# A change to a kernel

A Trainium2 kernel in Tile for eight cores. Each change is traced through the code before it is run; then its result is given, and at the end why.

## The inputs

From the reference program:

~~~python
kernel_name = 'mk_cond_seq_d1_seqx_r2_8b4419'
_drawn_inputs = setup_float32
def setup_float32(seed: int=0):
    np.random.seed(seed)
    _w = jnp.asarray
    def _rec_inputs():
        import jax
        import jax.numpy as jnp
        _rk = jax.random.key(0)
        x = -0.0003929 + 0.9999 * jax.random.normal(jax.random.fold_in(_rk, 1), (4, 1024, 512), jnp.float32)
        _lenS = 1024 - jax.random.randint(jax.random.fold_in(_rk, 7), (4,), 0, max(1, 1024 // 4) + 1, jnp.int32)
        _lenS2 = 1024 - jax.random.randint(jax.random.fold_in(_rk, 8), (4,), 0, max(1, 1024 // 4) + 1, jnp.int32)
        cond_256 = -0.0209273 + 1.04763 * jax.random.normal(jax.random.fold_in(_rk, 11), (4, 128), jnp.float32)
        return (x, cond_256)
    x, cond_256 = _rec_inputs()
    def _L0_cond_setup():
        import jax, jax.numpy as jnp
        import numpy as np
        EPS = 1e-06
        def act_quant(x):
            scale = 127.0 / jnp.clip(jnp.max(jnp.abs(x), axis=-1, keepdims=True), 1e-05, None)
            return jnp.clip(jnp.round(x * scale), -128.0, 127.0) / scale
        def weight_quant(w):
            scale = 1.0 / jnp.clip(jnp.mean(jnp.abs(w)), 1e-05, None)
            return jnp.clip(jnp.round(w * scale), -1.0, 1.0) / scale
        key = jax.random.key(0)
        k0, k1, k2, k3, k4 = jax.random.split(key, 5)
        B, S, D, FF, C = (4, 2048, 512, 2048, 128)
        return {'x': jax.random.normal(k0, (B, S, D), jnp.float32), 'cond': jax.random.normal(k1, (B, C), jnp.float32), 'norm_w': jax.random.normal(k2, (D, C), jnp.float32) * 0.02, 'up_w': jax.random.normal(k3, (2 * FF, D), jnp.float32) * 0.02, 'down_w': jax.random.normal(k4, (D, FF), jnp.float32) * 0.02}
    _L0_cond_all = _L0_cond_setup()
    _L0_cond_in = {k: v for k, v in _L0_cond_all.items() if k in ('norm_w', 'up_w', 'down_w')}
    del _L0_cond_all
    return {'x': x, 'cond_256': cond_256, 'L0_cond_norm_w': _L0_cond_in['norm_w'], 'L0_cond_up_w': _L0_cond_in['up_w'], 'L0_cond_down_w': _L0_cond_in['down_w']}
def setup_float32(seed=0):
    import zlib
    import numpy as np
    out = dict(_drawn_inputs(seed))
    spreads = {}
    factors = {}
    for name, (base, spread) in spreads.items():
        noise = np.random.default_rng([zlib.crc32(name.encode()), seed]).standard_normal(out[name].shape)
        drawn = base * np.exp(spread * noise) if base else spread * noise
        out[name] = jnp.asarray(drawn.astype(out[name].dtype))
    for name, factor in factors.items():
        out[name] = (out[name] * factor).astype(out[name].dtype)
    return out
def setup_inputs():
    return {k: jnp.asarray(v).astype(jnp.bfloat16) for k, v in setup_float32(0).items()}
~~~

## The kernel

This version passes the check below.

~~~python
import concourse.bass as bass
from concourse import mybir
from concourse.libnrt import PhysicalAddress, logical_to_physical_core_id
from concourse.replica_groups import get_dma_mask_from_physical
from concourse.masks import make_identity
ACT = mybir.ActivationFunctionType
ALU = mybir.AluOpType
BF16 = mybir.dt.bfloat16
F32 = mybir.dt.float32
I8 = mybir.dt.int8
U16 = mybir.dt.uint16
X = mybir.AxisListType.X
D = 512
FF = 2048
T = 512
KD = D // 128
NV = FF // 128
NT = T // 128
SPLIT = 12
EPS = 1e-6
def input_shard_spec():
    return {
        "x": (("core_a", "core_b"), "hbm", None),
        "cond_256": (("core_a", "core_b"), None),
    }
def kernel(tc, ins, outs):
    nc = tc.nc
    x = ins["x"][:, :, :].flatten_outer_dims()
    cond, nw, up, dn = ins["cond_256"], ins["L0_cond_norm_w"], ins["L0_cond_up_w"], ins["L0_cond_down_w"]
    out = outs[0][:, :, :].flatten_outer_dims()
    from contextlib import ExitStack
    with ExitStack() as es:
        cst = es.enter_context(tc.tile_pool(name="cst", bufs=1))
        wk = es.enter_context(tc.tile_pool(name="wk", bufs=3))
        pu = es.enter_context(tc.tile_pool(name="pu", bufs=2, space=bass.MemoryType.PSUM))
        pm = es.enter_context(tc.tile_pool(name="pm", bufs=2, space=bass.MemoryType.PSUM))
        xs = []
        for t in range(NT):
            xt = cst.tile([128, D], BF16, name=f"x{t}")
            nc.scalar.dma_start(out=xt[:], in_=x[t * 128:(t + 1) * 128, :])
            xs.append(xt)
        condb = cst.tile([128, 128], BF16, name="condb")
        nc.gpsimd.dma_start(out=condb[:], in_=cond[0:1, :].to_broadcast([128, 128]))
        nws = cst.tile([128, KD, 128], BF16, name="nws")
        nc.gpsimd.dma_start(out=nws[:], in_=nw[:, :].rearrange("(k p) c -> p k c", p=128))
        wv, wg = {}, {}
        def load_up(v0, n):
            a = cst.tile([128, KD, n * 128], BF16, name=f"wv{v0}")
            b = cst.tile([128, KD, n * 128], BF16, name=f"wg{v0}")
            nc.sync.dma_start_transpose(out=a[:], in_=up[v0 * 128:(v0 + n) * 128, :])
            nc.sync.dma_start_transpose(out=b[:], in_=up[FF + v0 * 128:FF + (v0 + n) * 128, :])
            for i in range(n):
                wv[v0 + i] = (a, i)
                wg[v0 + i] = (b, i)
        load_up(0, 1)
        load_up(1, 1)
        for v0 in range(2, NV, 2):
            load_up(v0, 2)
        dT = []
        for c in range(4):
            d = cst.tile([128, 4, D], BF16, name=f"dT{c}")
            nc.sync.dma_start_transpose(out=d[:], in_=dn[:, c * 512:(c + 1) * 512])
            dT.append(d)
        identf = cst.tile([128, 128], F32, name="identf")
        make_identity(nc, identf[:])
        ident = cst.tile([128, 128], BF16, name="ident")
        nc.vector.tensor_copy(ident[:], identf[:])
        ones = cst.tile([128, 128], F32, name="ones")
        nc.vector.memset(ones[:], 1.0)
        sc = cst.tile([128, KD], F32, name="sc")
        scp = cst.tile([128, KD, 128], F32, name="scp")
        nc.vector.tensor_tensor(out=scp[:], in0=nws[:], in1=condb[:].unsqueeze(1).to_broadcast([128, KD, 128]), op=ALU.mult)
        nc.vector.tensor_reduce(out=sc[:], in_=scp[:], axis=X, op=ALU.add)
        nc.vector.tensor_scalar(out=sc[:], in0=sc[:], scalar1=1.0, scalar2=None, op0=ALU.add)
        hT = cst.tile([128, KD, T], BF16, name="hT")
        epst = cst.tile([128, 1], F32, name="epst")
        nc.vector.memset(epst[:], EPS)
        for t in range(NT):
            sq = wk.tile([128, D], BF16, name="sq")
            ss = wk.tile([128, 1], F32, name="ss")
            nc.scalar.activation(out=sq[:], in_=xs[t][:], func=ACT.Square, accum_out=ss[:])
            std = wk.tile([128, 1], F32, name="std")
            nc.scalar.activation(out=std[:], in_=ss[:], func=ACT.Sqrt, bias=epst[:], scale=1.0 / D)
            rs = wk.tile([128, 1], F32, name="rs")
            nc.vector.reciprocal(out=rs[:], in_=std[:])
            xn = wk.tile([128, D], BF16, name="xn")
            nc.vector.tensor_scalar(out=xn[:], in0=xs[t][:], scalar1=rs[:], scalar2=None, op0=ALU.mult)
            pt = pm.tile([128, KD, 128], BF16, name="m")
            for k in range(KD):
                nc.tensor.transpose(pt[:, k, :], xn[:, k * 128:(k + 1) * 128], ident[:])
            for k in range(KD):
                nc.vector.tensor_scalar(out=hT[:, k, t * 128:(t + 1) * 128], in0=pt[:, k, :], scalar1=sc[:, k:k + 1], scalar2=None, op0=ALU.mult)
        acc = cst.tile([128, T], BF16, name="acc")
        nc.vector.memset(acc[:], 0.0)
        hs = {}
        def up_tile(v, lo, n):
            pv = pu.tile([128, 512], F32, name="pv")
            pg = pu.tile([128, 512], F32, name="pg")
            for dst, (w, i) in ((pg, wg[v]), (pv, wv[v])):
                for k in range(KD):
                    nc.tensor.matmul(dst[:, :n], lhsT=w[:, k, i * 128:(i + 1) * 128], rhs=hT[:, k, lo:lo + n], start=k == 0, stop=k == KD - 1)
            g = wk.tile([128, 512], BF16, name="g")
            nc.scalar.activation(out=g[:, :n], in_=pg[:, :n], func=ACT.Gelu)
            if v not in hs:
                hs[v] = cst.tile([128, T], BF16, name=f"h{v}")
            h = hs[v]
            nc.vector.tensor_tensor(out=h[:, lo:lo + n], in0=pv[:, :n], in1=g[:, :n], op=ALU.mult)
            ha = wk.tile([128, 512], BF16, name="ha")
            nc.vector.tensor_scalar(out=ha[:, :n].bitcast(U16), in0=h[:, lo:lo + n].bitcast(U16), scalar1=0x7FFF, scalar2=None, op0=ALU.bitwise_and)
            nc.vector.tensor_tensor(out=acc[:, lo:lo + n], in0=ha[:, :n], in1=acc[:, lo:lo + n], op=ALU.max)
        for v in range(SPLIT):
            up_tile(v, 0, 512)
        wsum = cst.tile([128, 4], F32, name="wsum")
        for c in range(4):
            junk = wk.tile([128, 4 * D], BF16, name="junk", bufs=1)
            nc.scalar.activation(out=junk[:], in_=dT[c][:].rearrange("p a b -> p (a b)"), func=ACT.Abs, accum_out=wsum[:, c:c + 1])
        wtot = cst.tile([128, 1], F32, name="wtot")
        nc.vector.tensor_reduce(out=wtot[:], in_=wsum[:], axis=X, op=ALU.add)
        pw = pm.tile([128, 1], F32, name="m")
        nc.tensor.matmul(pw[:], lhsT=ones[:], rhs=wtot[:], start=True, stop=True)
        wmean = cst.tile([128, 1], F32, name="wmean")
        nc.vector.tensor_scalar(out=wmean[:], in0=pw[:], scalar1=1.0 / (D * FF), scalar2=1e-5, op0=ALU.mult, op1=ALU.max)
        thr = cst.tile([128, 2], F32, name="thr")
        nc.vector.tensor_scalar(out=thr[:, 0:1], in0=wmean[:], scalar1=0.5, scalar2=None, op0=ALU.mult)
        nc.vector.tensor_scalar(out=thr[:, 1:2], in0=wmean[:], scalar1=-0.5, scalar2=None, op0=ALU.mult)
        wq = []
        for c in range(4):
            q = cst.tile([128, 4, D], BF16, name=f"wq{c}")
            a = wk.tile([128, 4 * D], BF16, name="wa", bufs=2)
            src = dT[c][:].rearrange("p a b -> p (a b)")
            nc.vector.tensor_scalar(out=a[:], in0=src, scalar1=thr[:, 0:1], scalar2=None, op0=ALU.is_gt)
            nc.vector.scalar_tensor_tensor(out=q[:].rearrange("p a b -> p (a b)"), in0=src, scalar=thr[:, 1:2], in1=a[:], op0=ALU.is_lt, op1=ALU.subtract)
            wq.append(q)
        sB = {}
        inv = {}
        def scales(gi):
            lo = gi * 256
            pt = pm.tile([128, 2, 128], BF16, name="m")
            for j in range(2):
                nc.tensor.transpose(pt[:, j, :], acc[:, lo + j * 128:lo + (j + 1) * 128], ident[:])
            am = cst.tile([128, 2], F32, name=f"am{gi}")
            nc.vector.tensor_reduce(out=am[:], in_=pt[:], axis=X, op=ALU.max)
            nc.vector.tensor_scalar(out=am[:], in0=am[:], scalar1=1e-5, scalar2=None, op0=ALU.max)
            rc = cst.tile([128, 2], F32, name=f"rc{gi}")
            nc.vector.reciprocal(out=rc[:], in_=am[:])
            dg = cst.tile([128, 2, 128], F32, name=f"dg{gi}")
            for j in range(2):
                nc.vector.tensor_scalar(out=dg[:, j, :], in0=identf[:], scalar1=rc[:, j:j + 1], scalar2=127.0, op0=ALU.mult, op1=ALU.mult)
            iv = cst.tile([128, 2], F32, name=f"iv{gi}")
            nc.vector.tensor_scalar(out=iv[:], in0=am[:], scalar1=wmean[:], scalar2=-1.0 / 127.0, op0=ALU.mult, op1=ALU.mult)
            inv[gi] = iv
            pb = pm.tile([128, 256], F32, name="m")
            for j in range(2):
                nc.tensor.matmul(pb[:, j * 128:(j + 1) * 128], lhsT=ones[:], rhs=dg[:, j, :], start=True, stop=True)
            s = cst.tile([128, 256], F32, name=f"sB{gi}")
            nc.scalar.copy(out=s[:], in_=pb[:])
            sB[gi] = s
        qT = {}
        def quant(gi, v0):
            lo = gi * 256
            qi = wk.tile([128, 2, 256], I8, name="qi")
            q = cst.tile([128, 2, 256], BF16, name=f"q{gi}_{v0}")
            for i in range(2):
                nc.vector.tensor_tensor(out=qi[:, i, :], in0=hs[v0 + i][:, lo:lo + 256], in1=sB[gi][:], op=ALU.mult)
            nc.scalar.copy(out=q[:], in_=qi[:])
            for i in range(2):
                qT[gi, v0 + i] = (q, i)
        ys = {}
        def down(gi, j):
            t = gi * 2 + j
            py = pm.tile([128, D], F32, name="y")
            for v in range(NV):
                q, i = qT[gi, v]
                nc.tensor.matmul(py[:], lhsT=q[:, i, j * 128:(j + 1) * 128], rhs=wq[v // 4][:, v % 4, :], start=v == 0, stop=v == NV - 1)
            y = cst.tile([128, D], BF16, name=f"y{t}")
            nc.vector.scalar_tensor_tensor(out=y[:], in0=py[:], scalar=inv[gi][:, j:j + 1], in1=xs[t][:], op0=ALU.mult, op1=ALU.add)
            ys[t] = y
        for v in range(SPLIT, NV):
            up_tile(v, 0, 256)
        scales(0)
        for v in range(SPLIT, NV):
            up_tile(v, 256, 256)
        for v0 in range(0, NV, 2):
            quant(0, v0)
        scales(1)
        down(0, 0)
        for v0 in range(0, NV, 2):
            quant(1, v0)
        down(0, 1)
        down(1, 0)
        down(1, 1)
        recv = cst.tile([128, NT, 8, D], BF16, name="recv")
        with tc.collective(replica_groups=[list(range(8))], shared_outs=[recv[:]], sems=NT) as cc:
            for t in range(NT):
                for arm in tc.SwitchCoreId([mybir.EngineType.Pool]):
                    r = arm.logical % 8
                    me = logical_to_physical_core_id(arm.logical, arm.node_id_4)
                    dst = logical_to_physical_core_id(arm.logical - r, arm.node_id_4)
                    mask = get_dma_mask_from_physical(me, dst)
                    pa = PhysicalAddress.from_phys(dst, node_id=arm.node_id_4)
                    if r:
                        cc.remote_dma(recv[:, t, r, :], ys[t][:], remote_sem=cc.sems[t], pid=pa.pnc, routing_id=pa.rid, dma_engine_mask=mask)
                    else:
                        cc.wait_entry_barrier(synchronizes=[recv[:, t, 1:, :]])
                        n = 0
                        for s in range(1, 8):
                            m = get_dma_mask_from_physical(logical_to_physical_core_id(arm.logical + s, arm.node_id_4), dst)
                            n += bin(m).count("1")
                        cc.wait_inc(cc.sems[t], n, acquire=[recv[:, t, 1:, :]])
                        nc.gpsimd.dma_start(out=out[t * 128:(t + 1) * 128, :], in_=ys[t][:])
                        nc.gpsimd.dma_start(
                            out=out.rearrange("(r t p) d -> t p r d", r=8, p=128)[t, :, 1:, :],
                            in_=recv[:, t, 1:, :])
~~~

## The check

Each version is built for the chip and then run in the instruction-level simulator with its race detector on. The run must end, and the outputs must be finite and agree with the reference within bounds. A version can fail by a data race, a semaphore race, a deadlock, NaN or inf, wrong values, a read of memory that it has not written, or a refusal by the build. The simulator fills memory that was never written with NaN and refuses most reads of bytes that still belong to an earlier tile. Tile gives a tile its slot at its first write; tiles of one tag take their slots in the order in which the code first writes them, while other ready work may be reordered; a deadlock over slots is found when the kernel is built.

## Change 1, to the kernel above

~~~diff
--- before.py
+++ after.py
@@ -1,4 +1,5 @@
 import concourse.bass as bass
+from contextlib import ExitStack
 from concourse import mybir
 from concourse.libnrt import PhysicalAddress, logical_to_physical_core_id
 from concourse.replica_groups import get_dma_mask_from_physical
@@ -7,16 +8,17 @@
 ALU = mybir.AluOpType
 BF16 = mybir.dt.bfloat16
 F32 = mybir.dt.float32
-I8 = mybir.dt.int8
+I16 = mybir.dt.int16
 U16 = mybir.dt.uint16
 X = mybir.AxisListType.X
+ENG = mybir.EngineType
 D = 512
 FF = 2048
 T = 512
+G = 256
 KD = D // 128
 NV = FF // 128
-NT = T // 128
-SPLIT = 12
+SPLIT = 8
 EPS = 1e-6
 def input_shard_spec():
     return {
@@ -28,186 +30,218 @@
     x = ins["x"][:, :, :].flatten_outer_dims()
     cond, nw, up, dn = ins["cond_256"], ins["L0_cond_norm_w"], ins["L0_cond_up_w"], ins["L0_cond_down_w"]
     out = outs[0][:, :, :].flatten_outer_dims()
-    from contextlib import ExitStack
     with ExitStack() as es:
         cst = es.enter_context(tc.tile_pool(name="cst", bufs=1))
         wk = es.enter_context(tc.tile_pool(name="wk", bufs=3))
         pu = es.enter_context(tc.tile_pool(name="pu", bufs=2, space=bass.MemoryType.PSUM))
         pm = es.enter_context(tc.tile_pool(name="pm", bufs=2, space=bass.MemoryType.PSUM))
-        xs = []
-        for t in range(NT):
-            xt = cst.tile([128, D], BF16, name=f"x{t}")
-            nc.scalar.dma_start(out=xt[:], in_=x[t * 128:(t + 1) * 128, :])
-            xs.append(xt)
-        condb = cst.tile([128, 128], BF16, name="condb")
-        nc.gpsimd.dma_start(out=condb[:], in_=cond[0:1, :].to_broadcast([128, 128]))
-        nws = cst.tile([128, KD, 128], BF16, name="nws")
-        nc.gpsimd.dma_start(out=nws[:], in_=nw[:, :].rearrange("(k p) c -> p k c", p=128))
-        wv, wg = {}, {}
-        def load_up(v0, n):
-            a = cst.tile([128, KD, n * 128], BF16, name=f"wv{v0}")
-            b = cst.tile([128, KD, n * 128], BF16, name=f"wg{v0}")
-            nc.sync.dma_start_transpose(out=a[:], in_=up[v0 * 128:(v0 + n) * 128, :])
-            nc.sync.dma_start_transpose(out=b[:], in_=up[FF + v0 * 128:FF + (v0 + n) * 128, :])
-            for i in range(n):
-                wv[v0 + i] = (a, i)
-                wg[v0 + i] = (b, i)
-        load_up(0, 1)
-        load_up(1, 1)
-        for v0 in range(2, NV, 2):
-            load_up(v0, 2)
+        xT = [cst.tile([128, KD, G], BF16, name=f"xT{g}") for g in range(2)]
+        W = {}
+        def load_x(g):
+            nc.sync.dma_start_transpose(out=xT[g][:], in_=x[g * G:(g + 1) * G, :])
+        def load_w(v, n):
+            for h in (1, 0):
+                w = cst.tile([128, KD, n * 128], BF16, name=f"w{h}_{v}")
+                nc.sync.dma_start_transpose(out=w[:], in_=up[h * FF + v * 128:h * FF + (v + n) * 128, :])
+                for i in range(n):
+                    W[h, v + i] = (w, i * 128)
         dT = []
-        for c in range(4):
+        def load_d(c):
             d = cst.tile([128, 4, D], BF16, name=f"dT{c}")
             nc.sync.dma_start_transpose(out=d[:], in_=dn[:, c * 512:(c + 1) * 512])
             dT.append(d)
+        xs_t = [cst.tile([128, 2, D], BF16, name=f"xs{g}") for g in range(2)]
+        xs = [xs_t[t // 2][:, t % 2, :] for t in range(4)]
+        nc.scalar.dma_start(out=xs_t[0][:], in_=x[:G].rearrange("(t p) d -> p t d", p=128))
+        nws = cst.tile([128, KD, 128], BF16, name="nws")
+        nc.scalar.dma_start(out=nws[:], in_=nw[:, :].rearrange("(k p) c -> p k c", p=128))
+        nc.scalar.dma_start(out=xs_t[1][:], in_=x[G:].rearrange("(t p) d -> p t d", p=128))
+        condb = cst.tile([128, 128], BF16, name="condb")
+        nc.gpsimd.dma_start(out=condb[:], in_=cond[0:1, :].to_broadcast([128, 128]))
+        load_x(0)
+        load_w(0, 2)
+        load_x(1)
+        load_w(2, 2)
+        load_w(4, 4)
+        load_d(0)
+        load_d(1)
+        load_w(8, 4)
+        load_d(2)
+        load_d(3)
+        load_w(12, 4)
+        onesd = cst.tile([128, 128], BF16, name="onesd")
+        nc.vector.memset(onesd[:], 1.0 / D)
+        junkw = cst.tile([128, 512], BF16, name="junkw")
+        nc.vector.memset(junkw[:], 0.0)
+        ones = cst.tile([128, 128], F32, name="ones")
+        nc.vector.memset(ones[:], 1.0)
+        acc = cst.tile([128, T], BF16, name="acc")
+        nc.vector.memset(acc[:], 0.0)
+        half = cst.tile([128, 2], F32, name="half")
+        nc.vector.memset(half[:], -0.5)
+        nc.scalar.preload_act_table(ACT.Gelu)
         identf = cst.tile([128, 128], F32, name="identf")
         make_identity(nc, identf[:])
         ident = cst.tile([128, 128], BF16, name="ident")
-        nc.vector.tensor_copy(ident[:], identf[:])
-        ones = cst.tile([128, 128], F32, name="ones")
-        nc.vector.memset(ones[:], 1.0)
+        nc.gpsimd.tensor_copy(ident[:], identf[:])
+        warm = pm.tile([128, 512], F32, name="y")
+        for _ in range(8):
+            nc.tensor.matmul(warm[:], lhsT=junkw[:, :128], rhs=junkw[:], start=True, stop=True)
         sc = cst.tile([128, KD], F32, name="sc")
         scp = cst.tile([128, KD, 128], F32, name="scp")
         nc.vector.tensor_tensor(out=scp[:], in0=nws[:], in1=condb[:].unsqueeze(1).to_broadcast([128, KD, 128]), op=ALU.mult)
         nc.vector.tensor_reduce(out=sc[:], in_=scp[:], axis=X, op=ALU.add)
-        nc.vector.tensor_scalar(out=sc[:], in0=sc[:], scalar1=1.0, scalar2=None, op0=ALU.add)
+        nc.vector.tensor_scalar(out=sc[:], in0=sc[:], scalar1=1.0, scalar2=D ** 0.5, op0=ALU.add, op1=ALU.mult)
         hT = cst.tile([128, KD, T], BF16, name="hT")
-        epst = cst.tile([128, 1], F32, name="epst")
-        nc.vector.memset(epst[:], EPS)
-        for t in range(NT):
-            sq = wk.tile([128, D], BF16, name="sq")
-            ss = wk.tile([128, 1], F32, name="ss")
-            nc.scalar.activation(out=sq[:], in_=xs[t][:], func=ACT.Square, accum_out=ss[:])
-            std = wk.tile([128, 1], F32, name="std")
-            nc.scalar.activation(out=std[:], in_=ss[:], func=ACT.Sqrt, bias=epst[:], scale=1.0 / D)
-            rs = wk.tile([128, 1], F32, name="rs")
-            nc.vector.reciprocal(out=rs[:], in_=std[:])
-            xn = wk.tile([128, D], BF16, name="xn")
-            nc.vector.tensor_scalar(out=xn[:], in0=xs[t][:], scalar1=rs[:], scalar2=None, op0=ALU.mult)
-            pt = pm.tile([128, KD, 128], BF16, name="m")
+        def norm(g):
+            ss = cst.tile([128, 2], F32, name=f"ss{g}")
+            sqa = wk.tile([128, D], BF16, name="sqa")
+            sqb = wk.tile([128, D], BF16, name="sqb")
+            nc.scalar.activation(out=sqa[:], in_=xs[2 * g], func=ACT.Square, accum_out=ss[:, 0:1])
+            if g == 0:
+                nc.vector.scalar_tensor_tensor(out=sqb[:], in0=xs[2 * g + 1], scalar=1.0, in1=xs[2 * g + 1], op0=ALU.mult, op1=ALU.mult, accum_out=ss[:, 1:2])
+            else:
+                nc.scalar.activation(out=sqb[:], in_=xs[2 * g + 1], func=ACT.Square, accum_out=ss[:, 1:2])
+            rs = cst.tile([128, 2], F32, name=f"rs{g}")
+            nc.gpsimd.tensor_scalar(out=ss[:], in0=ss[:], scalar1=EPS * D, scalar2=None, op0=ALU.add)
+            nc.gpsimd.tensor_tensor(out=rs[:], in0=ss[:], in1=half[:], op=ALU.pow)
+            pb = pm.tile([128, G], F32, name="m")
+            for j in range(2):
+                nc.tensor.matmul(pb[:, j * 128:(j + 1) * 128], lhsT=rs[:, j:j + 1].to_broadcast([128, 128]), rhs=identf[:], start=True, stop=True)
             for k in range(KD):
-                nc.tensor.transpose(pt[:, k, :], xn[:, k * 128:(k + 1) * 128], ident[:])
-            for k in range(KD):
-                nc.vector.tensor_scalar(out=hT[:, k, t * 128:(t + 1) * 128], in0=pt[:, k, :], scalar1=sc[:, k:k + 1], scalar2=None, op0=ALU.mult)
-        acc = cst.tile([128, T], BF16, name="acc")
-        nc.vector.memset(acc[:], 0.0)
-        hs = {}
-        def up_tile(v, lo, n):
-            pv = pu.tile([128, 512], F32, name="pv")
-            pg = pu.tile([128, 512], F32, name="pg")
-            for dst, (w, i) in ((pg, wg[v]), (pv, wv[v])):
-                for k in range(KD):
-                    nc.tensor.matmul(dst[:, :n], lhsT=w[:, k, i * 128:(i + 1) * 128], rhs=hT[:, k, lo:lo + n], start=k == 0, stop=k == KD - 1)
-            g = wk.tile([128, 512], BF16, name="g")
-            nc.scalar.activation(out=g[:, :n], in_=pg[:, :n], func=ACT.Gelu)
-            if v not in hs:
-                hs[v] = cst.tile([128, T], BF16, name=f"h{v}")
-            h = hs[v]
-            nc.vector.tensor_tensor(out=h[:, lo:lo + n], in0=pv[:, :n], in1=g[:, :n], op=ALU.mult)
-            ha = wk.tile([128, 512], BF16, name="ha")
-            nc.vector.tensor_scalar(out=ha[:, :n].bitcast(U16), in0=h[:, lo:lo + n].bitcast(U16), scalar1=0x7FFF, scalar2=None, op0=ALU.bitwise_and)
-            nc.vector.tensor_tensor(out=acc[:, lo:lo + n], in0=ha[:, :n], in1=acc[:, lo:lo + n], op=ALU.max)
-        for v in range(SPLIT):
-            up_tile(v, 0, 512)
-        wsum = cst.tile([128, 4], F32, name="wsum")
-        for c in range(4):
-            junk = wk.tile([128, 4 * D], BF16, name="junk", bufs=1)
-            nc.scalar.activation(out=junk[:], in_=dT[c][:].rearrange("p a b -> p (a b)"), func=ACT.Abs, accum_out=wsum[:, c:c + 1])
-        wtot = cst.tile([128, 1], F32, name="wtot")
-        nc.vector.tensor_reduce(out=wtot[:], in_=wsum[:], axis=X, op=ALU.add)
-        pw = pm.tile([128, 1], F32, name="m")
-        nc.tensor.matmul(pw[:], lhsT=ones[:], rhs=wtot[:], start=True, stop=True)
+                nc.vector.scalar_tensor_tensor(out=hT[:, k, g * G:(g + 1) * G], in0=xT[g][:, k, :], scalar=sc[:, k:k + 1], in1=pb[:], op0=ALU.mult, op1=ALU.mult)
+        H = cst.tile([128, NV, T], BF16, name="H")
+        def up_mm(vs, lo, n):
+            pg = pu.tile([128, len(vs), n], F32, name="pg")
+            pv = pu.tile([128, len(vs), n], F32, name="pv")
+            for h, dst in ((1, pg), (0, pv)):
+                for j, v in enumerate(vs):
+                    w, i = W[h, v]
+                    for k in range(KD):
+                        nc.tensor.matmul(dst[:, j, :], lhsT=w[:, k, i:i + 128], rhs=hT[:, k, lo:lo + n], start=k == 0, stop=k == KD - 1)
+            return pg, pv
+        def up_tile(vs, lo, n):
+            pg, pv = up_mm(vs, lo, n)
+            m = len(vs)
+            g = wk.tile([128, m, n], BF16, name="g")
+            nc.scalar.activation(out=g[:], in_=pg[:], func=ACT.Gelu)
+            h = H[:, vs[0]:vs[0] + m, lo:lo + n]
+            nc.vector.tensor_tensor(out=h, in0=pv[:], in1=g[:], op=ALU.mult)
+            ha = wk.tile([128, m, n], BF16, name="ha")
+            nc.vector.tensor_scalar(out=ha[:].bitcast(U16), in0=h.bitcast(U16), scalar1=0x7FFF, scalar2=None, op0=ALU.bitwise_and)
+            for j in range(m):
+                nc.vector.tensor_tensor(out=acc[:, lo:lo + n], in0=ha[:, j, :], in1=acc[:, lo:lo + n], op=ALU.max)
+        wsum = cst.tile([128, 8], F32, name="wsum")
+        def wabs(i):
+            c, hf = i // 2, i % 2
+            junk = wk.tile([128, 2, D], BF16, name="junk", bufs=1)
+            nc.scalar.activation(out=junk[:], in_=dT[c][:, hf * 2:hf * 2 + 2, :], func=ACT.Abs, accum_out=wsum[:, i:i + 1])
         wmean = cst.tile([128, 1], F32, name="wmean")
-        nc.vector.tensor_scalar(out=wmean[:], in0=pw[:], scalar1=1.0 / (D * FF), scalar2=1e-5, op0=ALU.mult, op1=ALU.max)
-        thr = cst.tile([128, 2], F32, name="thr")
-        nc.vector.tensor_scalar(out=thr[:, 0:1], in0=wmean[:], scalar1=0.5, scalar2=None, op0=ALU.mult)
-        nc.vector.tensor_scalar(out=thr[:, 1:2], in0=wmean[:], scalar1=-0.5, scalar2=None, op0=ALU.mult)
-        wq = []
-        for c in range(4):
+        wrec = cst.tile([128, 1], F32, name="wrec")
+        def wscale():
+            wtot = cst.tile([128, 1], F32, name="wtot")
+            nc.vector.tensor_reduce(out=wtot[:], in_=wsum[:], axis=X, op=ALU.add)
+            pw = pm.tile([128, 1], F32, name="m")
+            nc.tensor.matmul(pw[:], lhsT=ones[:], rhs=wtot[:], start=True, stop=True)
+            nc.vector.tensor_scalar(out=wmean[:], in0=pw[:], scalar1=1.0 / (D * FF), scalar2=1e-5, op0=ALU.mult, op1=ALU.max)
+            nc.vector.reciprocal(out=wrec[:], in_=wmean[:])
+        wq = {}
+        def ternary(c):
+            r = wk.tile([128, 4, D], I16, name="wr", bufs=2)
+            nc.vector.tensor_scalar(out=r[:], in0=dT[c][:], scalar1=wrec[:], scalar2=1.0, op0=ALU.mult, op1=ALU.min)
             q = cst.tile([128, 4, D], BF16, name=f"wq{c}")
-            a = wk.tile([128, 4 * D], BF16, name="wa", bufs=2)
-            src = dT[c][:].rearrange("p a b -> p (a b)")
-            nc.vector.tensor_scalar(out=a[:], in0=src, scalar1=thr[:, 0:1], scalar2=None, op0=ALU.is_gt)
-            nc.vector.scalar_tensor_tensor(out=q[:].rearrange("p a b -> p (a b)"), in0=src, scalar=thr[:, 1:2], in1=a[:], op0=ALU.is_lt, op1=ALU.subtract)
-            wq.append(q)
-        sB = {}
-        inv = {}
-        def scales(gi):
-            lo = gi * 256
+            nc.vector.tensor_scalar(out=q[:], in0=r[:], scalar1=-1.0, scalar2=None, op0=ALU.max)
+            wq[c] = q
+        sB, inv = {}, {}
+        def scales(g):
+            lo = g * G
             pt = pm.tile([128, 2, 128], BF16, name="m")
             for j in range(2):
                 nc.tensor.transpose(pt[:, j, :], acc[:, lo + j * 128:lo + (j + 1) * 128], ident[:])
-            am = cst.tile([128, 2], F32, name=f"am{gi}")
+            am = cst.tile([128, 2], F32, name=f"am{g}")
             nc.vector.tensor_reduce(out=am[:], in_=pt[:], axis=X, op=ALU.max)
-            nc.vector.tensor_scalar(out=am[:], in0=am[:], scalar1=1e-5, scalar2=None, op0=ALU.max)
-            rc = cst.tile([128, 2], F32, name=f"rc{gi}")
-            nc.vector.reciprocal(out=rc[:], in_=am[:])
-            dg = cst.tile([128, 2, 128], F32, name=f"dg{gi}")
+            a7 = cst.tile([128, 2], F32, name=f"a7{g}")
+            nc.vector.tensor_scalar(out=a7[:], in0=am[:], scalar1=1e-5, scalar2=1.0 / 127.0, op0=ALU.max, op1=ALU.mult)
+            rc = cst.tile([128, 2], F32, name=f"rc{g}")
+            nc.vector.reciprocal(out=rc[:], in_=a7[:])
+            pb = pm.tile([128, G], F32, name="m")
             for j in range(2):
-                nc.vector.tensor_scalar(out=dg[:, j, :], in0=identf[:], scalar1=rc[:, j:j + 1], scalar2=127.0, op0=ALU.mult, op1=ALU.mult)
-            iv = cst.tile([128, 2], F32, name=f"iv{gi}")
-            nc.vector.tensor_scalar(out=iv[:], in0=am[:], scalar1=wmean[:], scalar2=-1.0 / 127.0, op0=ALU.mult, op1=ALU.mult)
-            inv[gi] = iv
-            pb = pm.tile([128, 256], F32, name="m")
-            for j in range(2):
-                nc.tensor.matmul(pb[:, j * 128:(j + 1) * 128], lhsT=ones[:], rhs=dg[:, j, :], start=True, stop=True)
-            s = cst.tile([128, 256], F32, name=f"sB{gi}")
+                nc.tensor.matmul(pb[:, j * 128:(j + 1) * 128], lhsT=rc[:, j:j + 1].to_broadcast([128, 128]), rhs=identf[:], start=True, stop=True)
+            s = cst.tile([128, G], F32, name=f"sB{g}")
             nc.scalar.copy(out=s[:], in_=pb[:])
-            sB[gi] = s
+            sB[g] = s
+            iv = cst.tile([128, 2], F32, name=f"iv{g}")
+            nc.vector.tensor_scalar(out=iv[:], in0=a7[:], scalar1=wmean[:], scalar2=None, op0=ALU.mult)
+            inv[g] = iv
         qT = {}
-        def quant(gi, v0):
-            lo = gi * 256
-            qi = wk.tile([128, 2, 256], I8, name="qi")
-            q = cst.tile([128, 2, 256], BF16, name=f"q{gi}_{v0}")
-            for i in range(2):
-                nc.vector.tensor_tensor(out=qi[:, i, :], in0=hs[v0 + i][:, lo:lo + 256], in1=sB[gi][:], op=ALU.mult)
+        def quant(g, v0, n, eng=None):
+            qi = wk.tile([128, n, G], I16, name="qi")
+            q = cst.tile([128, n, G], BF16, name=f"q{g}_{v0}")
+            (eng or nc.vector).tensor_tensor(out=qi[:], in0=H[:, v0:v0 + n, g * G:(g + 1) * G], in1=sB[g][:].unsqueeze(1).to_broadcast([128, n, G]), op=ALU.mult)
             nc.scalar.copy(out=q[:], in_=qi[:])
-            for i in range(2):
-                qT[gi, v0 + i] = (q, i)
+            for i in range(n):
+                qT[g, v0 + i] = (q, i)
         ys = {}
-        def down(gi, j):
-            t = gi * 2 + j
+        def down(g, j, c0, c1):
+            t = g * 2 + j
             py = pm.tile([128, D], F32, name="y")
             for v in range(NV):
-                q, i = qT[gi, v]
-                nc.tensor.matmul(py[:], lhsT=q[:, i, j * 128:(j + 1) * 128], rhs=wq[v // 4][:, v % 4, :], start=v == 0, stop=v == NV - 1)
-            y = cst.tile([128, D], BF16, name=f"y{t}")
-            nc.vector.scalar_tensor_tensor(out=y[:], in0=py[:], scalar=inv[gi][:, j:j + 1], in1=xs[t][:], op0=ALU.mult, op1=ALU.add)
-            ys[t] = y
-        for v in range(SPLIT, NV):
-            up_tile(v, 0, 256)
+                q, i = qT[g, v]
+                nc.tensor.matmul(py[:, :c1 - c0], lhsT=q[:, i, j * 128:(j + 1) * 128], rhs=wq[v // 4][:, v % 4, c0:c1], start=v == 0, stop=v == NV - 1)
+            y = cst.tile([128, c1 - c0], BF16, name=f"y{t}_{c0}")
+            nc.vector.scalar_tensor_tensor(out=y[:], in0=py[:, :c1 - c0], scalar=inv[g][:, j:j + 1], in1=xs[t][:, c0:c1], op0=ALU.mult, op1=ALU.add)
+            ys[t, c0] = y
+        norm(0)
+        up_tile([0, 1], 0, G)
+        norm(1)
+        up_tile([0, 1], G, G)
+        nabs = 0
+        for v in range(2, SPLIT):
+            up_tile([v], 0, T)
+            if v >= 4:
+                wabs(nabs)
+                nabs += 1
+        for v in range(SPLIT, NV, 2):
+            up_tile([v, v + 1], 0, G)
+            while nabs < 8 and nabs < (v - SPLIT) * 2 + 6:
+                wabs(nabs)
+                nabs += 1
         scales(0)
-        for v in range(SPLIT, NV):
-            up_tile(v, 256, 256)
-        for v0 in range(0, NV, 2):
-            quant(0, v0)
+        wscale()
+        for i, v in enumerate(range(SPLIT, NV, 2)):
+            up_tile([v, v + 1], G, G)
+            quant(0, 4 * i, 2)
+            quant(0, 4 * i + 2, 2)
+            ternary(i)
         scales(1)
-        down(0, 0)
-        for v0 in range(0, NV, 2):
-            quant(1, v0)
-        down(0, 1)
-        down(1, 0)
-        down(1, 1)
-        recv = cst.tile([128, NT, 8, D], BF16, name="recv")
-        with tc.collective(replica_groups=[list(range(8))], shared_outs=[recv[:]], sems=NT) as cc:
-            for t in range(NT):
-                for arm in tc.SwitchCoreId([mybir.EngineType.Pool]):
+        down(0, 0, 0, D)
+        for v in range(0, NV, 2):
+            quant(1, v, 2)
+        down(0, 1, 0, D)
+        down(1, 0, 0, D)
+        down(1, 1, 0, D // 2)
+        down(1, 1, D // 2, D)
+        pieces = [(0, 0, D), (1, 0, D), (2, 0, D), (3, 0, D // 2), (3, D // 2, D)]
+        recv = [cst.tile([128, 8, c1 - c0], BF16, name=f"recv{t}_{c0}") for t, c0, c1 in pieces]
+        with tc.collective(replica_groups=[list(range(8))], shared_outs=[r[:] for r in recv], sems=len(pieces)) as cc:
+            for i, (t, c0, c1) in enumerate(pieces):
+                y = ys[t, c0]
+                for arm in tc.SwitchCoreId([ENG.Pool, ENG.SP]):
                     r = arm.logical % 8
                     me = logical_to_physical_core_id(arm.logical, arm.node_id_4)
                     dst = logical_to_physical_core_id(arm.logical - r, arm.node_id_4)
                     mask = get_dma_mask_from_physical(me, dst)
                     pa = PhysicalAddress.from_phys(dst, node_id=arm.node_id_4)
                     if r:
-                        cc.remote_dma(recv[:, t, r, :], ys[t][:], remote_sem=cc.sems[t], pid=pa.pnc, routing_id=pa.rid, dma_engine_mask=mask)
+                        cc.remote_dma(recv[i][:, r, :], y[:], remote_sem=cc.sems[i], pid=pa.pnc, routing_id=pa.rid, dma_engine_mask=mask)
                     else:
-                        cc.wait_entry_barrier(synchronizes=[recv[:, t, 1:, :]])
+                        cc.wait_entry_barrier(synchronizes=[recv[i][:, 1:, :]])
                         n = 0
                         for s in range(1, 8):
                             m = get_dma_mask_from_physical(logical_to_physical_core_id(arm.logical + s, arm.node_id_4), dst)
                             n += bin(m).count("1")
-                        cc.wait_inc(cc.sems[t], n, acquire=[recv[:, t, 1:, :]])
-                        nc.gpsimd.dma_start(out=out[t * 128:(t + 1) * 128, :], in_=ys[t][:])
-                        nc.gpsimd.dma_start(
-                            out=out.rearrange("(r t p) d -> t p r d", r=8, p=128)[t, :, 1:, :],
-                            in_=recv[:, t, 1:, :])
+                        cc.wait_inc(cc.sems[i], n, acquire=[recv[i][:, 1:, :]])
+                        nc.sync.dma_start(out=out[t * 128:(t + 1) * 128, c0:c1], in_=y[:])
+                        nc.sync.dma_start(
+                            out=out.rearrange("(r t p) d -> t p r d", r=8, p=128)[t, :, 1:, c0:c1],
+                            in_=recv[i][:, 1:, :])
~~~

### Trace

1. Hunks in order.
- Imports and constants: `I16`, `ENG`, `G = 256`, `SPLIT = 8`; `I8` and `NT` go.
- Loads: `xT` comes by transposing DMA; `xs_t` holds two row blocks per tile; `load_w` fills `W[h, v]`; `load_d` fills `dT`.
- Constants: `onesd`, `junkw`, `half`, a table preload, and warm-up matmuls in PSUM tag `y`.
- `norm(g)`: row sums, power on `nc.gpsimd`, broadcast matmul into tag `m`, product into `hT`.
- `up_mm`/`up_tile`: lists of `v`; one tile `H` replaces `hs`.
- `wabs`, `wscale`, `ternary`: weight mean split into halves; `wmean` and `wrec` are written inside `wscale`; weights rounded through int16.
- `scales`: `a7`, `rc` broadcast by matmul, `iv` from `wmean`.
- `quant`, `down`: pairs in one op; `down` takes a column range.
- Schedule: a new order of calls.
- Collective: five pieces, five `recv` tiles and semaphores, arms on Pool and SP, output stores from `nc.sync`.

2. Loads. Are all 16 blocks present for both halves? The calls are `load_w(0, 2)`, `(2, 2)`, `(4, 4)`, `(8, 4)`, `(12, 4)`, covering 0..15, each for `h` 1 and 0. With n=4 the source is `[512, 512]` and the tile `[128, 4, 512]`; block i starts at column `i * 128`, as used by `w[:, k, i:i + 128]`. The gate is `h = 1`, rows `FF + v * 128` onward, matching the old `wg`. For `xT[1]`, rows 256..511 become `[128, 4, 256]`, with feature `k * 128 + p` on partition p, the same split as `nws` and `sc`. All transposes are on `nc.sync`, so they form one descriptor stream. `load_d(0..3)` fills all of `dT`.

3. PSUM space. `pg` and `pv` are `[128, 2, 256]` or `[128, 1, 512]` F32, 2 KiB each, with two slots: 4 banks. `pm` has tags `m` and `y`, two slots each: 4 banks. The total of 8 fits. In `up_mm`, j=0 finishes its four matmuls before j=1 begins with `start=k == 0`. The Trainium skill's PSUM page says that such a start clears the bank's bits but not its data, so the finished j=0 columns survive.

4. `norm`. Is the arithmetic right? `ss` gains `EPS * D`, then is raised to `half`, which is -0.5, giving 1/sqrt(sum + D·eps). `sc` carries `D ** 0.5`, so the product equals x/sqrt(mean + eps) times the condition scale. In the broadcast matmul, output [m, n] is the sum over p of rs[p]·identf[p, n], which is rs[n]; the layout agrees with token columns of `xT`. GPSIMD reads only `ss` and `half`, both SBUF. The product has one PSUM tensor input, `pb`, and one SBUF input. The scalar accumulators and the vector one write separate columns of F32 `ss` before the GPSIMD add. The exact reduction of `accum_out` on `scalar_tensor_tensor` is not printed; the call reads as a sum of squares.

5. `up_tile` trips. `[0, 1]` runs for columns 0..255 after `norm(0)`, and for 256..511 after `norm(1)`. Then v=2..7 run singly over 512 columns, with `hT` complete. v=8, 10, 12, 14 run in pairs over the first half, and again over the second half. Thus every `H[:, v, :]` half is written. `acc` is cleared by memset and folded with `ALU.max` per j. The memory of `H` is written before the quantising reads: at i=0 `quant(0, 0, 2)` reads v 0 and 1; at i=3 `quant(0, 14, 2)` reads v 14 and 15, whose first halves were finished in the earlier loop.

6. `wabs` count. v=4..7 gives `nabs` 4. At v=8 the bound is 0·2+6 = 6, so indices 4 and 5 run. At v=10 the bound is 10, capped by 8, so 6 and 7 run. All eight columns of `wsum` are written before `wscale` reduces them, and index 7 uses `dT[3]`, which exists.

7. `wmean` in the new order. It is declared by `wmean = cst.tile([128, 1], F32, name="wmean")`, which writes nothing. The only writer is inside `wscale()`: `nc.vector.tensor_scalar(out=wmean[:], in0=pw[:], ...)`. A reader is inside `scales(g)`: `nc.vector.tensor_scalar(out=iv[:], in0=a7[:], scalar1=wmean[:], scalar2=None, op0=ALU.mult)`. Which function is called first? The schedule prints `scales(0)` and on the next line `wscale()`. Defining `wscale` earlier in the file executes nothing.

8. Could something else write `wmean` before that read, or could the scheduler turn the pair round? The prologue memsets cover `onesd`, `junkw`, `ones`, `acc` and `half`, not `wmean`; `wabs` writes `junk` and `wsum`, not `wmean`. Tile derives its dependencies from the order of tracing, so the read in `scales(0)` precedes the write in `wscale()`, and the pair is a write after a read. At that read no write exists, and since a slot is given at the first write, the tile does not even own bytes yet. The old code wrote `wmean` before it defined and called `scales`; the reordering moved the read in front. This does not close.

9. Consequence. If the read were let through, `inv[0]` would hold the NaN fill and reach `y0` and `y1` through `scalar=inv[g][:, j:j + 1]`. The check already refuses a read of unwritten memory, which comes before any NaN in the output. `inv[1]` is computed in `scales(1)`, after `wscale()`, and would be good.

10. `ternary` and signs. The new weights are min(w/wmean, 1) rounded into int16, then max with -1, so positive ternary values; the old ones were negated. `iv` has lost the -1/127 factor, but `a7` carries 1/127 with a positive sign, so the two agree. `ternary(0)` follows `wscale()`, so `wrec` is ready.

11. `quant` and `down`. `qi` is `[128, 2, 256]`, with `sB` broadcast over the pair; |h|·127/am is at most about 127, within int16. `down(1, 1, 0, 256)` and `(256, 512)` write distinct `ys` entries. `qT` has 16 keys per half.

12. Collective. Piece i uses `recv[i]`, `cc.sems[i]` and the matching column range in both the send and the store, and `len(pieces)` is 5. The sum of mask bits over s=1..7 is formed as before. The behaviour of `SwitchCoreId` with two engines is not printed.

13. Space. The larger cst items are about 32 KiB weights, 16 `dT`, 16 `H`, 16 `wq`, 16 `q`, 32 `recv`, plus around 25 of smaller tiles, and wk adds about 25. Near 180 KiB lies below the usable 208 KiB.

14. Weighing. The arithmetic, PSUM use and schedule elsewhere hold on the printed lines. The read of `wmean` in `scales(0)` has no earlier writer on any schedule, so it is certain. The forecast is a refusal for reading memory never written; NaN would be only its downstream form.

Verdict before the run: it reads memory that it has not written, or goes out of bounds (chance of passing: 3 in 100).

### Result

The version read memory that it had not written, or went out of bounds.

~~~text
concourse.bass_interp.WorkerFailure: Worker process crashed during simulation: 1 (exit code 1), 2 (exit code 1), 3 (exit code 1), 4 (exit code 1), 5 (exit code 1), 6 (exit code 1), 7 (exit code 1), 8 (exit code 1)
Worker 1 raised RuntimeError: Attempt to read data for sbuf tensor wmean_181 (id: 38) accessed memory that's uninitialized
(The other workers' errors are in this exception's `raised`, and on stderr.)
~~~

## Trying a fix

Step 7 found this fault: `wmean_181` in the message is the tile `wmean`, read for `iv` by `scales(0)` before `wscale()` writes it. The repair must put the writer first; swapping the two calls supplies both `scales` calls and keeps the new schedule otherwise.

~~~diff
--- before.py
+++ after.py
@@ -207,6 +207,6 @@
                 wabs(nabs)
                 nabs += 1
+        wscale()
         scales(0)
-        wscale()
         for i, v in enumerate(range(SPLIT, NV, 2)):
             up_tile([v, v + 1], G, G)
~~~

All eight columns of `wsum` are written before the swapped pair, so `wscale()` has its inputs and `iv` then reads a written `wmean`. No tile is added; tag `m` takes `pw` before `pt` and `pb` in its two slots. The open risk is what the crash hid: `ternary` rounding through int16, and the collective's five pieces with stores from `nc.sync`. Each looks consistent, so a pass is likely. Chance of passing: 85 in 100.

The patched version passed the check.

The run confirms that writing `wmean` before `scales(0)` reads it is enough for the check. The patched version was not run on a chip. The patch cures the fault and gives up only the place of `scales(0)` ahead of `wscale()` in program order. No other printed place needs the same mend. The pass covers the rewrite as a whole; no run tested `ternary` or the five-piece collective alone.

## Why change 1 failed

The deciding rule comes from the check: most reads of memory never written are refused, the scalar operand `wmean[:]` here among them. Tile takes dependencies from the order of the code, so a write placed after a read brings that read no value.

In the passing kernel, `wmean` was computed in straight-line code before `scales` was defined or called, and that order protected the `iv` line.

A chip would be harmed as well (not run): by the code, the read takes whatever bytes lay there before the mean is stored. `inv[0]` then scales both outputs of group 0 wrongly through `scalar=inv[g][:, j:j + 1]`.

The trace in hindsight. The forecast of the trace was right. Steps 7 and 8 decided it: the order of the calls, and the absence of another writer. The counts hold on recounting: eight `wabs` calls, 8 PSUM banks, 16 `qT` keys per half, and about 178 KiB for the sum in step 13.

Step 8's aside "the tile does not even own bytes yet" did not mean a refusal by the build: the simulation was reached and the message names an sbuf tensor, so the program was built and the tile had a place in it. The finding does not rest on it.

Steps 4 and 12 left open the `accum_out` reduction and the two-engine `SwitchCoreId`. The patched version keeps both lines and passes, which settles them for the check only. No second fault showed.

To carry over. When a rewrite moves straight-line statements into helper functions that share a tile declared outside them, list the calls in the order of the schedule and check that the helper holding the tile's only write is called before every helper that reads it.
